# A change to a kernel

A Trainium2 kernel in raw Bass. Each change is traced through the code before it is run; then its result is given, and at the end why.

## The inputs

From the reference program:

~~~python
kernel_name = 'mk_xattn_ffn_d1_seqx_r8_073fe8'
~~~

The reference program's inputs, by name, type and shape:

~~~text
x: float32 [8, 128, 256]
ctx_512: float32 [8, 128, 64]
L0_xattn_Wq: float32 [256, 256]
L0_xattn_Wkv_expand: float32 [512, 64]
L0_xattn_Wout: float32 [256, 256]
L0_ffn_gate_weight: float32 [8, 256]
L0_ffn_gate_lora_A: float32 [16, 256]
L0_ffn_gate_lora_B: float32 [8, 16]
L0_ffn_gate_up_proj: float32 [8, 256, 256]
L0_ffn_down_proj: float32 [8, 128, 256]
L0_ffn_gup_lora_A: float32 [8, 16, 256]
L0_ffn_gup_lora_B: float32 [8, 256, 16]
L0_ffn_down_lora_A: float32 [8, 16, 128]
L0_ffn_down_lora_B: float32 [8, 256, 16]
~~~

## The kernel

This version passes the check below. Parts that the changes do not touch are left out, as marked.

~~~python
import concourse.bass as bass
from concourse import mybir
from contextlib import ExitStack
F32 = mybir.dt.float32
F32R = mybir.dt.float32r
BF16 = mybir.dt.bfloat16
ALU = mybir.AluOpType
ACT = mybir.ActivationFunctionType
AX = mybir.AxisListType
def cross_attention_moe_kernel(nc, x, ctx_kv, Wq, Wkv, Wout, gate_w, gate_A, gate_B,
                               gate_up, down, gup_A, gup_B, down_A, down_B, out):
    P = 128
    B, S, H = x.shape
    L = ctx_kv.shape[2]
    HD = 16
    NH = H // HD
    E = gate_w.shape[0]
    R = gate_A.shape[0]
    I = down.shape[1]
    HC = H // P
    NT = B
    GT = 4
    NG = NT // GT
    GN = GT * P
    NC = NH // 4
    VW = HD + 1
    SLOTS_Q = (0, 0, 0, 1, 1, 2)
    SLOTS_K = (0, 1, 2, 0, 1, 0)
    NS = len(SLOTS_Q)
    KS = NS * HD
    KM = KS + 3
    SCALE = 0.25
    LORA = 2.0
    EPS = 1e-5
    MASKED = -2.0 ** 127
    ONE_ONE = 1.00193786621093750
    ORDER = (2, 3, 0, 1)
    ROUTER_AT = GT + 1
    HEAD_AT = lambda i: i % HC * (NH // HC) + i // HC
    NM = (HC + 1) * E // 2
    EARLY = 6
    MERGE_BANK = lambda n: (3, 3, 4, 6, 3, 4)[n] if n < EARLY else (4, 6)[n % 2]
    MERGE_STEPS = (NM - EARLY) // 2
    ctx = ExitStack()
    with ctx:
        def sb(name, shape, dt=F32):
            return ctx.enter_context(nc.sbuf_tensor(name, shape, dt))
        def sem(name):
            return ctx.enter_context(nc.semaphore(name))
# ... lines 50 to 80 left out
        dn_hi = sb("dn_hi", [P, E, H], F32R)
        probsT = sb("probsT", [P, 2, NH, P])
        q_st = sb("q_st", [KM, 3, NH, P], BF16)
        k_st = sb("k_st", [KM, 3, NH, P], BF16)
        v_sb = sb("v_sb", [P, NT, NH, VW])
        xT_hi = sb("xT_hi", [P, HC, NT * P], F32R)
        xT_lo = sb("xT_lo", [P, HC, NT * P], F32R)
# ... lines 88 to 94 left out
        minus_half = sb("minus_half", [P, NT])
        m_sb = sb("m_sb", [P, 2, NH])
        m_rest = sb("m_rest", [P, NH])
        m_parts = sb("m_parts", [P, 3, NH], BF16)
        mT = sb("mT", [3 * NH, P], BF16)
        oT_sb = sb("oT_sb", [P, 4, P])
        r_den = sb("r_den", [P, NH])
        o_nat = sb("o_nat", [P, NH, HD])
        oT_hi = sb("oT_hi", [P, HC, P], F32R)
        oT_lo = sb("oT_lo", [P, HC, P], F32R)
# ... lines 105 to 120 left out
        w_parts = sb("w_parts", [P, GT, 3, E], BF16)
        wT = sb("wT", [3 * E, NG, GN], BF16)
        pick = sb("pick", [3 * E, E, P], BF16)
        dnA_bd = raw[:, :].rearrange("p (e n) -> p e n", e=E)
        with nc.sbuf_tensor("upA_bd", [P, E, H], F32) as upA_bd:
# ... lines 126 to 128 left out
        with ExitStack() as early:
            def sbe(name, shape, dt=F32):
                return early.enter_context(nc.sbuf_tensor(name, shape, dt))
# ... lines 132 to 137 left out
        qk_dram = nc.dram_tensor("qk_parts", (2, NT, 3, HD, NH // HC, HC, P), BF16, kind="Internal").ap()
        bank = [ctx.enter_context(nc.psum_tensor(f"bank{i}", [P, 512], F32)) for i in range(8)]
        X2_BANK = lambda t: (bank[7][:, HC * P:2 * HC * P] if t < NT - 1 else bank[5][:, 0:HC * P])\
            .rearrange("p (a n) -> p a n", a=HC)
        QK_BANK = lambda j: bank[(5, 6, 7, 2)[j]]
        QK_PART = lambda j, t: parts[:, j // HC, t, :, j % HC, :]
        def merge_slice(w_up, w_dn, n):
            if n < HC * E // 2:
                c, e0 = divmod(2 * n, E)
                return w_up[:, c, e0:e0 + 2, :]
            e0 = 2 * n - HC * E
            return w_dn[:, e0:e0 + 2, :]
# ... lines 150 to 154 left out
        def S_(name):
            if name not in made:
                made[name] = sem(name)
            return made[name]
# ... lines 159 to 166 left out
        def _(sp):
            for g in range(NG):
                if g == 0:
                    sp.dma_start(x_sb[:, 0:GT, :], x_v[:, 0:GT, :]).then_inc(ld["x0"], 16)
                    sp.dma_start(wkv_raw, wkv_v).then_inc(ld["wkv"], 16)
                    sp.dma_start(ctx_sb[:, :, :], ctx_v).then_inc(ld["ctx"], 16)
                    sp.dma_start(wq_raw, Wq.rearrange("(c p) h -> p c h", p=P)).then_inc(ld["wq"], 16)
                else:
                    sp.dma_start(x_sb[:, GT:NT, :], x_v[:, GT:NT, :]).then_inc(ld["x1"], 16)
            sp.dma_start(upA_raw[:, :], gup_A.rearrange("e r h -> (e r) h")).then_inc(ld["upA"], 16)
# ... lines 177 to 188 left out
            def write_parts(g, which):
                sp.wait_ge(S_("k_part3" if which else "q_part3"), HC * (g + 1))
                for t in range(3):
                    dst = qk_dram[which, g * GT:(g + 1) * GT, t].rearrange("t d h c n -> (d h) t (c n)")
                    sp.dma_start(dst, parts[:, which, t, :, :, :].rearrange("p t c n -> p t (c n)"))\
                        .then_inc(S_("k_written" if which else "q_written"), 16)
            def load_stack(b):
                if b >= 3:
# ... lines 197 to 203 left out
                for part, (first, count) in enumerate(((0, 3), (3, 2), (5, 1))):
                    src = qk_dram[0, b, part].rearrange("d h c n -> d (h c n)")[None].to_broadcast([count, HD, NH * P])
                    dst = q_st[first * HD:(first + count) * HD, b % 3, :, :].rearrange("p h n -> p (h n)")
                    sp.dma_start(dst, src).then_inc(stack_loaded[b % 3], 16)
            def load_max(b):
                sp.wait_ge(S_("mT_copied"), b + 1)
                sp.dma_start(q_st[KS:KM, b % 3, :, :], mT[:, :]).then_inc(m_loaded[b % 2], 16)
            write_parts(0, 1)
            write_parts(0, 0)
# ... lines 213 to 217 left out
            for b in range(NT):
                if b + 1 < NT:
                    load_max(b + 1)
                if b + 3 < NT:
                    load_stack(b + 3)
            for g in range(NG):
                for k in range(2):
                    sp.wait_ge(S_("out_ready"), 2 * g + k + 1)
                    t0 = g * GT + 2 * k
                    sp.dma_start(out_v[:, t0:t0 + 2, :], x_sb[:, t0:t0 + 2, :]).then_inc(S_("stored"), 16)
            sp.wait_ge(S_("stored"), 16 * 2 * NG)
        @block.gpsimd
        def _(pool):
            step = [0]
            def link(ins):
                step[0] += 1
                ins.then_inc(S_("pool_chain"), 1)
                pool.wait_ge(S_("pool_chain"), step[0])
# ... lines 236 to 240 left out
            def k_third_parts(g):
                for i in range(HC):
                    pool.wait_ge(S_("part2"), 4 * g + i + 1)
                    pool.tensor_tensor(QK_PART(ORDER[i], 2), rest[:, i, :].rearrange("p (t n) -> p t n", t=GT),
                                       QK_PART(ORDER[i], 1), ALU.subtract).then_inc(S_("k_part3"), 1)
            def normaliser(which, lo, hi, name, n):
                pool.wait_ge(S_(name), n)
                link(pool.tensor_scalar(var_eps[:, lo:hi], mv[:, which, lo:hi, 1], EPS, None, ALU.add))
                pool.tensor_tensor(rstd[:, which, lo:hi], var_eps[:, lo:hi], minus_half[:, lo:hi], ALU.pow)\
                    .then_inc(S_("rstd1_ready" if which == 0 else "rstd2_ready"), 1)
            pool.wait_ge(S_("ident_made"), 1)
            pool.memset(k_st[KS:KM, :, :, :].bitcast(F32), ONE_ONE).then_inc(S_("k_ones"), 1)
# ... lines 253 to 282 left out
            def merge_low(n):
                if n == 0:
                    pool.wait_ge(S_("k_written"), 16 * 3 * NG)
                    pool.wait_ge(S_("q_written"), 16 * 3 * NG)
                    pool.wait_ge(S_("k_part3"), 2 * NG)
                    pool.wait_ge(S_("q_part3"), 2 * NG)
                    pool.wait_ge(S_("v_proj"), 2 * NG)
                    pool.wait_ge(S_("q_proj"), 2 * NG)
                pool.wait_ge(S_("highs_ready"), n + 1)
                pool.tensor_tensor(merge_slice(up_lo, dn_lo, n), merge_slice(up_w, dn_w, n),
                                   merge_slice(up_hi, dn_hi, n).bitcast(F32), ALU.subtract).then_inc(S_("lows_ready"), 1)
# ... lines 294 to 306 left out
        def _(act):
            def high(out_, in_, done, scale=1.0):
                act.activation(out_, in_, ACT.Copy, scale=scale).then_inc(S_(done), 1)
            def first_part(g, i):
                j = ORDER[i]
                act.wait_ge(S_("q_proj" if j < HC else "k_proj"), HC * g + j % HC + 1)
                if g:
                    act.wait_ge(S_("q_written" if j < HC else "k_written"), 16 * 3 * g)
                high(QK_PART(j, 0), QK_BANK(j)[:, :].rearrange("p (t n) -> p t n", t=GT), "part1")
            def second_part(g, i):
                act.wait_ge(S_("rest_ready"), 4 * g + i + 1)
                high(QK_PART(ORDER[i], 1), rest[:, i, :].rearrange("p (t n) -> p t n", t=GT), "part2")
            act.wait_ge(S_("wkv_T"), 1)
# ... lines 320 to 323 left out
            for ic in range(HC):
                high(wqT_hi[:, ic, :].rearrange("p (a d h) -> p a h d", a=HC, d=HD),
                     bank[2][:, ic * H:(ic + 1) * H].rearrange("p (a h d) -> p a h d", a=HC, d=HD), "wq_hi_ready", SCALE)
            for g in range(NG):
                act.wait_ge(S_("c_T"), g + 1)
                if g:
# ... lines 330 to 332 left out
                for ic in range(HC):
                    act.wait_ge(S_("x_T"), HC * g + ic + 1)
                    high(xT_hi[:, ic, xT_src(g)], bank[ic][:, :], "xT_hi_ready")
                first_part(g, 0)
                first_part(g, 1)
                for k in range(2):
                    act.wait_ge(S_("v_proj"), 2 * g + k + 1)
                    t0 = g * GT + 2 * k
                    high(v_sb[:, t0:t0 + 2, :, 0:HD],
                         bank[3 + k][:, :].rearrange("p (t h d) -> p t h d", t=2, d=HD), "v_ready")
                second_part(g, 0)
                second_part(g, 1)
                if g == 1:
                    act.wait_ge(S_("wo_T"), 1)
                    high(woT_hi[:, :, :].rearrange("p a n -> p (a n)"), bank[0][:, :], "wo_hi_ready")
                    act.wait_ge(S_("wr_T"), 1)
                    act.wait_ge(S_("wr_zero"), 2)
                    high(wr_hi[:, :, 0:E], bank[1][:, 0:HC * E].rearrange("p (a e) -> p a e", a=HC), "wr_hi_ready")
                first_part(g, 2)
                first_part(g, 3)
                second_part(g, 2)
                second_part(g, 3)
                if g == 0:
                    act.wait_ge(S_("gb_T"), 1)
                    high(gbT[:, :], bank[3][0:R, 0:E], "gbT_ready", LORA)
            def merge_high(n):
                act.wait_ge(S_("merged"), n + 1)
                high(merge_slice(up_hi, dn_hi, n), merge_slice(up_w, dn_w, n), "highs_ready")
            def copy_logits(g, bk):
                act.wait_ge(S_("lgT_ready"), g + 1)
                high(lgT[:, :], bk[0:E, :], "lgT_copied")
            def exp_logits(g):
                act.wait_ge(S_("lsub_ready"), g + 1)
                act.activation(lexp[:, :, :], lsub[:, :, :], ACT.Exp).then_inc(S_("lexp_ready"), 1)
            def copy_weights(g, bk):
                act.wait_ge(S_("wT_ready"), g + 1)
                act.activation(wT[:, g, :], bk[0:3 * E, 0:GN // 2].bitcast(BF16), ACT.Copy).then_inc(S_("wT_copied"), 1)
            def mT_copy(b):
                act.wait_ge(S_("mT_ready"), b + 1)
                if b:
                    act.wait_ge(m_loaded[(b - 1) % 2], 16 * ((b - 1) // 2 + 1))
                act.activation(mT[:, :], bank[5][0:3 * NH, 0:P // 2].bitcast(BF16), ACT.Copy).then_inc(S_("mT_copied"), 1)
            def exp_chunk(b, c):
                act.wait_ge(S_("sT_ready"), NC * b + c + 1)
                if b >= 2 and c == 0:
                    act.wait_ge(S_("pv_done"), b - 1)
                act.activation(probsT[:, b % 2, 4 * c:4 * c + 4, :].rearrange("p h n -> p (h n)"),
                               bank[2 + c % 2][:, :], ACT.Exp).then_inc(S_("exp_done"), 1)
            def silu_step(n):
                act.wait_ge(S_("gate_ready"), n + 1)
                if n >= 2:
                    act.wait_ge(S_("gated_ready"), n - 1)
                act.activation(silu[:, n % 2, :], bank[n % 2][:, :], ACT.Silu).then_inc(S_("silu_ready"), 1)
            def x2T_high(t):
                act.wait_ge(S_("x2_T"), t + 1)
                high(xT_hi[:, :, t * P:(t + 1) * P], X2_BANK(t), "x2T_hi")
            for n in range(EARLY // 2):
                merge_high(n)
            mT_copy(0)
            for b in range(NT + 1):
                if b < NT:
                    exp_chunk(b, 0)
                    exp_chunk(b, 1)
                if b == 0:
                    for n in range(EARLY // 2, EARLY):
                        merge_high(n)
                if b == NT:
                    copy_weights(0, bank[4])
                if b >= 2:
                    x2T_high(b - 2)
                if b == NT:
                    silu_step(1)
                if b < NT:
                    exp_chunk(b, 2)
                    exp_chunk(b, 3)
                if 1 <= b <= NT:
                    act.wait_ge(S_("o_T"), b)
                    if b >= 2:
                        act.wait_ge(S_("o_out"), b - 1)
                    high(oT_hi[:, :, :].rearrange("p a n -> p (a n)"), bank[6][:, 0:HC * P], "oT_hi_ready")
                if b < MERGE_STEPS:
                    merge_high(EARLY + 2 * b)
                if b < NT:
                    if b + 1 < NT:
                        mT_copy(b + 1)
                    act.wait_ge(S_("pv_done"), b + 1)
                    if b:
                        act.wait_ge(S_("on_ready"), b)
                    high(oT_sb[:, :, :].rearrange("p a n -> p (a n)"), bank[4][:, :], "oT_copied")
                if b < MERGE_STEPS:
                    merge_high(EARLY + 2 * b + 1)
                if b == NT - 1:
                    act.wait_ge(S_("lows_ready"), NM)
                    silu_step(0)
                if b == ROUTER_AT:
                    copy_logits(0, bank[6])
                if b == ROUTER_AT + 1:
                    exp_logits(0)
            for n in range(NG * E):
                k = n % 2
                act.wait_ge(S_("h_ready"), n + 1)
                if n >= 2:
                    act.wait_ge(S_("down_done"), n - 1)
                high(h_hi[:, k, :], h_f[:, k, :], "h_hi_ready")
                if n + 2 < NG * E:
                    silu_step(n + 2)
                if n == 0:
                    x2T_high(NT - 1)
                if n == 2:
                    copy_logits(1, bank[5])
                if n == 3:
                    exp_logits(1)
                if n == 5:
                    copy_weights(1, bank[5])
        @block.vector
        def _(dve):
            step = [0]
            def link(ins):
                step[0] += 1
                ins.then_inc(S_("dve_chain"), 1)
                dve.wait_ge(S_("dve_chain"), step[0])
            def low(out_, in_, hi, done, scale=1.0):
                dve.scalar_tensor_tensor(out=out_, in0=in_, scalar=scale, in1=hi.bitcast(F32), op0=ALU.mult,
                                         op1=ALU.subtract).then_inc(S_(done), 1)
            def norm_stats(which, t, done, src=None):
                link(dve.bn_stats(stats[:, which, t, :], x_sb[:, t, :]))
                dve.bn_aggr(mv[:, which, t, :], stats[:, which, t, :]).then_inc(S_(done), 1)
            def normalise(which, t, out_, done):
                dve.tensor_scalar(out_, x_sb[:, t, :], mv[:, which, t, 0:1], rstd[:, which, t:t + 1],
                                  ALU.subtract, ALU.mult).then_inc(S_(done), 1)
            def normalise_group(g):
                dve.wait_ge(S_("rstd1_ready"), g + 1)
                if g:
                    dve.wait_ge(S_("x_T"), HC * g)
                for t in range(GT):
                    normalise(0, g * GT + t, xhat[:, t, :], "xhat_ready")
# ... lines 469 to 471 left out
            def group_stats(g):
                dve.wait_ge(ld[f"x{g}"], 16)
                for t in range(g * GT, (g + 1) * GT):
                    norm_stats(0, t, "mv1_ready")
            def input_lows(g):
                dve.wait_ge(S_("cT_hi"), g + 1)
                low(cT[L:P, :], bank[4][L:P, :], cT[L:P, :], "cT_lo")
                for ic in range(HC):
                    dve.wait_ge(S_("xT_hi_ready"), HC * g + ic + 1)
                    low(xT_lo[:, ic, xT_src(g)], bank[ic][:, :], xT_hi[:, ic, xT_src(g)], "xT_lo_ready")
            def remainder(g, i):
                j = ORDER[i]
                dve.wait_ge(S_("part1"), 4 * g + i + 1)
                if g:
                    if i < HC:
                        dve.wait_ge(S_("k_part3"), HC * (g - 1) + i + 1)
                    else:
                        dve.wait_ge(S_("q_part3"), HC * (g - 1) + i - HC + 1)
                dve.tensor_tensor(rest[:, i, :].rearrange("p (t n) -> p t n", t=GT),
                                  QK_BANK(j)[:, :].rearrange("p (t n) -> p t n", t=GT), QK_PART(j, 0), ALU.subtract)\
                    .then_inc(S_("rest_ready"), 1)
            def q_third_part(g, i):
                dve.wait_ge(S_("part2"), 4 * g + i + 1)
                dve.tensor_tensor(QK_PART(ORDER[i], 2), rest[:, i, :].rearrange("p (t n) -> p t n", t=GT),
                                  QK_PART(ORDER[i], 1), ALU.subtract).then_inc(S_("q_part3"), 1)
            def merge(n):
                if n == 0:
                    dve.wait_ge(ld["up"], 32)
                if n == HC * E // 2:
                    dve.wait_ge(ld["dn"], 16)
                dve.wait_ge(S_("lora_product"), n + 1)
                w = merge_slice(up_w, dn_w, n)
                dve.tensor_tensor(w, bank[MERGE_BANK(n)][:, :].rearrange("p (e n) -> p e n", e=2), w, ALU.add)\
                    .then_inc(S_("merged"), 1)
            group_stats(0)
            dve.wait_ge(S_("wkv_hi_ready"), 2)
# ... lines 508 to 543 left out
            remainder(1, 3)
            for n in range(1, EARLY // 2):
                merge(n)
            def max_chunk(b, c):
                dve.wait_ge(S_("s_ready"), NC * b + c + 1)
                dve.reduce_max(m_sb[:, b % 2, 4 * c:4 * c + 4], bank[c % 2][:, :].rearrange("p (h n) -> p h n", h=4), AX.X)\
                    .then_inc(S_("max_done"), 1)
            def max_parts(b):
                m = m_sb[:, b % 2, :]
                dve.wait_ge(S_("max_done"), NC * (b + 1))
                if b:
                    dve.wait_ge(S_("mT_ready"), b)
                link(dve.tensor_scalar(m_parts[:, 0, :], m, -1.0, None, ALU.mult))
                link(dve.scalar_tensor_tensor(out=m_rest[:, :], in0=m, scalar=-1.0, in1=m_parts[:, 0, :],
                                              op0=ALU.mult, op1=ALU.subtract))
                link(dve.tensor_copy(m_parts[:, 1, :], m_rest[:, :]))
                dve.tensor_tensor(m_parts[:, 2, :], m_rest[:, :], m_parts[:, 1, :], ALU.subtract)\
                    .then_inc(S_("m_parts_ready"), 1)
            def route_logits(g):
                dve.wait_ge(S_("lg_ready"), g + 1)
                link(dve.tensor_copy(lg[:, :, :], bank[5][:, 0:GT * E].rearrange("p (t e) -> p t e", e=E)))
                link(dve.reduce_max(lmax[:, :], lg[:, :, :], AX.X))
                dve.tensor_tensor(lsub[:, :, :], lg[:, :, :], lmax[:, :, None].to_broadcast([P, GT, E]), ALU.subtract)\
                    .then_inc(S_("lsub_ready"), 1)
            def route_choose(g):
                other = lg[:, :, None, :].to_broadcast([P, GT, E, E])
                mine = lg[:, :, :, None].to_broadcast([P, GT, E, E])
                link(dve.tensor_tensor(above[:, :, :, :], other, mine, ALU.is_gt))
                link(dve.tensor_tensor(equal[:, :, :, :], other, mine, ALU.is_equal))
                link(dve.tensor_tensor(equal[:, :, :, :], equal[:, :, :, :],
                                       earlier[:, None, :, :].to_broadcast([P, GT, E, E]), ALU.mult))
                link(dve.tensor_tensor(above[:, :, :, :], above[:, :, :, :], equal[:, :, :, :], ALU.add))
                link(dve.reduce_sum(rank[:, :, :], above[:, :, :, :], AX.X))
                link(dve.tensor_scalar(chosen[:, :, :], rank[:, :, :], 1.5, None, ALU.is_lt))
            def route_weights(g):
                dve.wait_ge(S_("lexp_ready"), g + 1)
                link(dve.tensor_tensor(lpick[:, :, :], lexp[:, :, :], chosen[:, :, :], ALU.mult))
                link(dve.reduce_sum(lsum[:, :], lpick[:, :, :], AX.X))
                link(dve.reciprocal(linv[:, :], lsum[:, :]))
                link(dve.tensor_tensor(wts[:, :, :], lpick[:, :, :], linv[:, :, None].to_broadcast([P, GT, E]), ALU.mult))
                link(dve.tensor_copy(w_parts[:, :, 0, :], wts[:, :, :]))
                link(dve.tensor_tensor(w_rest[:, :, :], wts[:, :, :], w_parts[:, :, 0, :], ALU.subtract))
                link(dve.tensor_copy(w_parts[:, :, 1, :], w_rest[:, :, :]))
                dve.tensor_tensor(w_parts[:, :, 2, :], w_rest[:, :, :], w_parts[:, :, 1, :], ALU.subtract)\
                    .then_inc(S_("w_parts_ready"), 1)
            def add_residual(g):
                dve.wait_ge(S_("down_done"), (g + 1) * E)
                for k in range(2):
                    t0 = g * GT + 2 * k
                    dve.tensor_tensor(x_sb[:, t0:t0 + 2, :], bank[6 + k][:, :].rearrange("p (t n) -> p t n", t=2),
                                      x_sb[:, t0:t0 + 2, :], ALU.add).then_inc(S_("out_ready"), 1)
            def gate(n):
                k = n % 2
                if n == 0:
                    dve.wait_ge(S_("lows_ready"), NM)
                dve.wait_ge(S_("silu_ready"), n + 1)
                dve.wait_ge(S_("up_ready"), n + 1)
                dve.tensor_tensor(gated[:, k, :], bank[2 + k][:, :], silu[:, k, :], ALU.mult).then_inc(S_("gated_ready"), 1)
            def weigh(n):
                k = n % 2
                dve.wait_ge(S_("gated_ready"), n + 1)
                dve.wait_ge(S_("weight_ready"), n + 1)
                dve.tensor_tensor(h_f[:, k, :], bank[4][:, :], gated[:, k, :], ALU.mult).then_inc(S_("h_ready"), 1)
            for c in range(NC):
                max_chunk(0, c)
            max_parts(0)
            max_chunk(1, 0)
            max_chunk(1, 1)
            max_chunk(1, 2)
            q_third_part(1, 2)
            q_third_part(1, 3)
            for n in range(EARLY // 2, EARLY):
                merge(n)
            dve.wait_ge(S_("router_consts"), 1)
            def x2_normalise(t):
                dve.wait_ge(S_("rstd2_ready"), t + 1)
                if t:
                    dve.wait_ge(S_("x2_T"), t)
                normalise(1, t, x2hat[:, :], "x2hat_ready")
            def x2T_low(t):
                dve.wait_ge(S_("x2T_hi"), t + 1)
                low(xT_lo[:, :, t * P:(t + 1) * P], X2_BANK(t), xT_hi[:, :, t * P:(t + 1) * P], "x2T_lo")
            for b in range(NT + 1):
                if b + 1 < NT:
                    max_chunk(b + 1, 3)
                    max_parts(b + 1)
                if b >= 2:
                    x2_normalise(b - 2)
                if b == NT:
                    gate(0)
                if 1 <= b <= NT:
                    dve.wait_ge(S_("on_ready"), b)
                    on = bank[5][:, :].rearrange("p (h w) -> p h w", h=NH)
                    link(dve.reciprocal(r_den[:, :], on[:, :, HD]))
                    dve.tensor_tensor(o_nat[:, :, :], on[:, :, 0:HD], r_den[:, :, None].to_broadcast([P, NH, HD]), ALU.mult)\
                        .then_inc(S_("o_nat_ready"), 1)
                if b + 2 < NT:
                    max_chunk(b + 2, 0)
                if b < MERGE_STEPS:
                    merge(EARLY + 2 * b)
                if b >= 2:
                    x2T_low(b - 2)
                if 1 <= b <= NT:
                    dve.wait_ge(S_("oT_hi_ready"), b)
                    low(oT_lo[:, :, :].rearrange("p a n -> p (a n)"), bank[6][:, 0:HC * P],
                        oT_hi[:, :, :].rearrange("p a n -> p (a n)"), "oT_lo_ready")
                if b + 2 < NT:
                    max_chunk(b + 2, 1)
                if 1 <= b <= NT:
                    t = b - 1
                    if b == ROUTER_AT + 2:
                        route_choose(0)
                    if b == NT:
                        weigh(0)
                    dve.wait_ge(S_("o_out"), b)
                    link(dve.tensor_tensor(x_sb[:, t, :], bank[7][:, 0:H], x_sb[:, t, :], ALU.add))
                    norm_stats(1, t, "mv2_ready")
                if b < MERGE_STEPS:
                    merge(EARLY + 2 * b + 1)
                if b + 2 < NT:
                    max_chunk(b + 2, 2)
                if b == ROUTER_AT + 1:
                    route_logits(0)
                if b == ROUTER_AT + 2:
                    route_weights(0)
            for n in range(NG * E):
                g, e = divmod(n, E)
                k = n % 2
                if n:
                    weigh(n)
                if n + 1 < NG * E:
                    gate(n + 1)
                if n == 1:
                    x2T_low(NT - 1)
                if n == E:
                    add_residual(0)
                dve.wait_ge(S_("h_hi_ready"), n + 1)
                dve.tensor_tensor(h_lo[:, k, :], h_f[:, k, :], h_hi[:, k, :].bitcast(F32), ALU.subtract)\
                    .then_inc(S_("h_lo_ready"), 1)
                if n == 0:
                    x2_normalise(NT - 1)
                if n == 3:
                    route_logits(1)
                    route_choose(1)
                if n == 4:
                    route_weights(1)
            add_residual(1)
        @block.tensor
        def _(pe):
            def products(out_, pairs, done=None, start=True, stop=True, **kw):
                for i, (a, m) in enumerate(pairs):
                    last = pe.matmul(out_, a, m, start=start and i == 0, stop=stop and i == len(pairs) - 1, **kw)
                if done:
                    last.then_inc(S_(done), 1)
            def transpose_twice(out_, in_):
                pe.transpose(out_[0:L, :], in_, ident[:, :])
                return pe.matmul(out_[L:P, :], in_, ident[:, :], start=True, stop=True)
# ... lines 701 to 705 left out
            def context_T(g):
                if g == 0:
                    pe.wait_ge(ld["ctx"], 16)
                else:
                    pe.wait_ge(S_("v_ready"), 2 * g)
                for t in range(GT):
                    last = transpose_twice(bank[4][:, t * P:(t + 1) * P], ctx_sb[:, g * GT + t, :])
                last.then_inc(S_("c_T"), 1)
            def x_T(g):
                pe.wait_ge(S_("xhat_ready"), GT * (g + 1))
                if g:
                    pe.wait_ge(S_("xT_lo_ready"), HC * g)
                for ic in range(HC):
                    for t in range(GT):
                        last = pe.transpose(bank[ic][:, t * P:(t + 1) * P], xhat[:, t, ic * P:(ic + 1) * P], ident[:, :])
                    last.then_inc(S_("x_T"), 1)
            def kv_proj(g):
# ... lines 723 to 727 left out
                if g:
                    pe.wait_ge(S_("rest_ready"), 4 * g)
                    pe.wait_ge(S_("v_ready"), 2 * g)
                for oc in range(HC):
                    cols = slice(oc * P, (oc + 1) * P)
                    products(QK_BANK(HC + oc)[:, :], [(wkv_hi[:, cols], cT[:, :]), (wkv_lo[:, cols], cT[:, :])], "k_proj")
                if g:
                    pe.wait_ge(S_("merged"), 1)
                for k in range(2):
                    for t in range(2):
                        tok = slice((2 * k + t) * P, (2 * k + t + 1) * P)
                        products(bank[3 + k][:, t * H:(t + 1) * H],
                                 [(cT[:, tok], wkv_hi[:, H:2 * H]), (cT[:, tok], wkv_lo[:, H:2 * H])],
                                 "v_proj" if t else None)
            def q_proj(g):
                pe.wait_ge(S_("xT_lo_ready"), HC * (g + 1))
                for oc in range(HC):
                    cols = slice(oc * P, (oc + 1) * P)
                    products(QK_BANK(oc)[:, :],
                             [(w[:, ic, cols], xt[:, ic, xT_src(g)]) for ic in range(HC)
                              for w, xt in ((wqT_hi, xT_hi), (wqT_hi, xT_lo), (wqT_lo, xT_hi))], "q_proj")
            pe.wait_ge(ld["wq"], 16)
            for ic in range(HC):
                for oc in range(HC):
                    last = pe.transpose(bank[2][:, ic * H + oc * P:ic * H + (oc + 1) * P],
                                        wq_raw[:, oc, ic * P:(ic + 1) * P], ident[:, :])
            last.then_inc(S_("wq_T"), 1)
            context_T(0)
            x_T(0)
            kv_proj(0)
            q_proj(0)
            x_T(1)
            context_T(1)
            pe.wait_ge(ld["gate"], 48)
            pe.wait_ge(S_("v_ready"), 2)
            pe.transpose(bank[3][0:R, 0:E], gb_raw[:, :], ident[0:E, 0:E]).then_inc(S_("gb_T"), 1)
            pe.wait_ge(S_("gbT_ready"), 1)
            pe.wait_ge(ld["upB"], 32)
            pe.wait_ge(ld["dnB"], 32)
            for k, b_raw in enumerate((upB_raw, dnB_raw)):
                for c in range(HC):
                    last = pe.transpose(bank[3][:, k * H + c * P:k * H + (c + 1) * P],
                                        b_raw[:, c, :, :].rearrange("p e r -> p (e r)"), ident[:, :])
            last.then_inc(S_("lora_T"), 1)
            def lora_product(n):
                if n == 0:
                    pe.wait_ge(S_("lora_ready"), 1)
                    pe.wait_ge(S_("upA_spread"), 1)
                if n == 1:
                    pe.wait_ge(S_("v_ready"), 2 * NG)
                if n == 3:
                    pe.wait_ge(S_("rest_ready"), 4 * NG)
                if EARLY // 2 < n <= EARLY + 1:
                    pe.wait_ge(S_("merged"), (2, 3, 6, 4)[n - EARLY // 2 - 1])
                if n == HC * E // 2:
                    pe.wait_ge(S_("dnA_spread"), 1)
                for k in range(2):
                    out_ = bank[MERGE_BANK(n)][:, k * H:(k + 1) * H]
                    if n < HC * E // 2:
                        c, e0 = divmod(2 * n, E)
                        pair = (upA_bd[:, e0 + k, c * P:(c + 1) * P], loraBT[:, 0, :])
                    else:
                        pair = (dnA_bd[:, 2 * n - HC * E + k, :], loraBT[:, 1, :])
                    products(out_, [pair], "lora_product" if k else None)
            lora_product(0)
            kv_proj(1)
            pe.wait_ge(ld["wo"], 16)
            pe.wait_ge(S_("xT_lo_ready"), HC * NG)
            for ic in range(HC):
                for oc in range(HC):
                    last = pe.transpose(bank[0][:, ic * H + oc * P:ic * H + (oc + 1) * P],
                                        wo_raw[:, oc, ic * P:(ic + 1) * P], ident[:, :])
            last.then_inc(S_("wo_T"), 1)
            for ic in range(HC):
                products(bank[1][:, ic * E:(ic + 1) * E],
                         [(gw_raw[:, ic * P:(ic + 1) * P], ident[0:E, 0:E]), (ga_raw[:, ic * P:(ic + 1) * P], gbT[:, :])],
                         "wr_T" if ic else None)
            q_proj(1)
            for n in range(1, EARLY // 2):
                lora_product(n)
            def s_chunk(b, c):
                n = NC * b + c
                if c == 0:
                    pe.wait_ge(stack_loaded[b % 3], 16 * 6 * (b // 3 + 1))
                if b == 0 and c == 0:
                    pe.wait_ge(S_("wo_lo_ready"), 1)
                    pe.wait_ge(S_("wr_lo_ready"), 1)
                if n >= 2:
                    pe.wait_ge(S_("max_done"), n - 1)
                pe.matmul(bank[c % 2][:, :], ident_b[:, :], causal[:, :, :].rearrange("p h n -> p (h n)"),
                          start=True, stop=True, skip_group_check=True)
                for j in range(4):
                    h = 4 * c + j
                    last = pe.matmul(bank[c % 2][:, j * P:(j + 1) * P], q_st[0:KS, b % 3, h, :], k_st[0:KS, b % 3, h, :],
                                     start=False, stop=True, skip_group_check=True)
                last.then_inc(S_("s_ready"), 1)
            def sT_chunk(b, c):
                n = NC * b + c
                if c == 0:
                    pe.wait_ge(m_loaded[b % 2], 16 * (b // 2 + 1))
                if n == 1:
                    pe.wait_ge(S_("merged"), 5)
                if n >= 2:
                    pe.wait_ge(S_("exp_done"), n - 1)
                for j in range(4):
                    h = 4 * c + j
                    last = pe.matmul(bank[2 + c % 2][:, j * P:(j + 1) * P], k_st[0:KM, b % 3, h, :], q_st[0:KM, b % 3, h, :],
                                     start=True, stop=True)
                last.then_inc(S_("sT_ready"), 1)
            def max_T(b):
                if b == 0:
                    pe.wait_ge(S_("rest_ready"), 4 * NG)
                pe.wait_ge(S_("m_parts_ready"), b + 1)
                pe.transpose(bank[5][0:3 * NH, 0:P // 2].bitcast(BF16), m_parts[:, :, :].rearrange("p t h -> p (t h)"),
                             ident_b[:, :]).then_inc(S_("mT_ready"), 1)
            def lgT(g, bk):
                pe.wait_ge(S_("x2T_lo"), GT * (g + 1))
                products(bk[:, :], [(w[:, ic, :], xt[:, ic, xT_src(g)]) for ic in range(HC)
                                    for w, xt in ((wr_hi, xT_hi), (wr_hi, xT_lo), (wr_lo, xT_hi))], "lgT_ready")
            def lg_T(g):
                pe.wait_ge(S_("lgT_copied"), g + 1)
                for t in range(GT):
                    last = pe.transpose(bank[5][:, t * E:(t + 1) * E], lgT_rows[:, t * P:(t + 1) * P], ident[0:E, 0:E])
                last.then_inc(S_("lg_ready"), 1)
            def w_T(g, bk):
                pe.wait_ge(S_("w_parts_ready"), g + 1)
                for t in range(GT):
                    last = pe.transpose(bk[0:3 * E, t * P // 2:(t + 1) * P // 2].bitcast(BF16),
                                        w_parts[:, t, :, :].rearrange("p k e -> p (k e)"), ident_b[:, :])
                last.then_inc(S_("wT_ready"), 1)
            def gate_up_half(n, half, done):
                g, e = divmod(n, E)
                cols = slice(half * I, (half + 1) * I)
                products(bank[2 * half + n % 2][:, :],
                         [(w[:, ic, e, cols], xt[:, ic, xT_src(g)]) for ic in range(HC)
                          for w, xt in ((up_hi, xT_hi), (up_hi, xT_lo), (up_lo, xT_hi))], done)
            def gate_step(n):
                if n >= 2:
                    pe.wait_ge(S_("silu_ready"), n - 1)
                gate_up_half(n, 0, "gate_ready")
            def up_step(n):
                if n >= 2:
                    pe.wait_ge(S_("gated_ready"), n - 1)
                gate_up_half(n, 1, "up_ready")
            def weight_step(n):
                g, e = divmod(n, E)
                if e == 0:
                    pe.wait_ge(S_("wT_copied"), g + 1)
                if n:
                    pe.wait_ge(S_("h_ready"), n)
                products(bank[4][:, :], [(pick[:, e, :], wT[:, g, :])], "weight_ready")
            def down_step(n):
                g, e = divmod(n, E)
                k = n % 2
                pe.wait_ge(S_("h_lo_ready"), n + 1)
                if n == 0:
                    pe.wait_ge(S_("mv2_ready"), NT)
                    pe.wait_ge(S_("x2T_lo"), NT - 1)
                if e == 0 and g:
                    pe.wait_ge(S_("out_ready"), 2 * g)
                for t in range(GT):
                    tok = slice(t * P, (t + 1) * P)
                    for i, (a, w) in enumerate(((h_hi, dn_hi), (h_hi, dn_lo), (h_lo, dn_hi))):
                        last = pe.matmul(bank[6 + t // 2][:, (t % 2) * H:(t % 2 + 1) * H], a[:, k, tok], w[:, e, :],
                                         start=e == 0 and t % 2 == 0 and i == 0, stop=e == E - 1 and i == 2,
                                         skip_group_check=True)
                last.then_inc(S_("down_done"), 1)
            pe.wait_ge(S_("causal_made"), 1)
            pe.wait_ge(S_("k_ones"), 1)
            pe.wait_ge(S_("v_ones"), 1)
            for c in range(NC):
                s_chunk(0, c)
            s_chunk(1, 0)
            max_T(0)
            s_chunk(1, 1)
            s_chunk(1, 2)
            for n in range(EARLY // 2, EARLY):
                lora_product(n)
            def x2_T(t):
                pe.wait_ge(S_("x2hat_ready"), t + 1)
                for ic in range(HC):
                    last = pe.transpose(X2_BANK(t)[:, ic, :], x2hat[:, ic * P:(ic + 1) * P], ident[:, :])
                last.then_inc(S_("x2_T"), 1)
            for b in range(NT + 1):
                if b + 1 < NT:
                    s_chunk(b + 1, 3)
                if b == NT:
                    pe.wait_ge(S_("exp_done"), NC * NT)
                    up_step(0)
                    up_step(1)
                if b < NT:
                    sT_chunk(b, 0)
                if b < NT:
                    sT_chunk(b, 1)
                if 1 <= b <= NT:
                    pe.wait_ge(S_("oT_copied"), b)
                    if b < NT:
                        pe.wait_ge(S_("mT_copied"), b + 1)
                    if b == ROUTER_AT + 2:
                        pe.wait_ge(S_("lsub_ready"), 1)
                    for c in range(4):
                        last = pe.transpose(bank[5][:, c * P:(c + 1) * P], oT_sb[:, c, :], ident[:, :])
                    last.then_inc(S_("on_ready"), 1)
                if b + 2 < NT:
                    s_chunk(b + 2, 0)
                if b < MERGE_STEPS:
                    lora_product(EARLY + 2 * b)
                if b == NT:
                    w_T(0, bank[4])
                if b >= 2:
                    x2_T(b - 2)
                if b == NT:
                    weight_step(0)
                if b < NT:
                    sT_chunk(b, 2)
                    sT_chunk(b, 3)
                if 1 <= b <= NT:
                    pe.wait_ge(S_("o_nat_ready"), b)
                    if b == ROUTER_AT + 1:
                        pe.wait_ge(S_("lgT_copied"), 1)
                    if b <= MERGE_STEPS:
                        pe.wait_ge(S_("merged"), EARLY + 2 * b)
                    for ic in range(HC):
                        last = pe.transpose(bank[6][:, ic * P:(ic + 1) * P],
                                            o_nat[:, :, :].rearrange("p h d -> p (h d)")[:, ic * P:(ic + 1) * P], ident[:, :])
                    last.then_inc(S_("o_T"), 1)
                if b + 1 < NT:
                    max_T(b + 1)
                if b + 2 < NT:
                    s_chunk(b + 2, 1)
                if b == NT - 1:
                    pe.wait_ge(S_("lows_ready"), NM)
                    pe.wait_ge(S_("max_done"), NC * NT)
                    gate_step(0)
                if 1 <= b <= NT:
                    pe.wait_ge(S_("oT_lo_ready"), b)
                    if b >= 2:
                        pe.wait_ge(S_("x2T_lo"), b - 1)
                    products(bank[7][:, 0:H], [(a[:, ic, :], w[:, ic, :]) for ic in range(HC)
                                               for a, w in ((oT_hi, woT_hi), (oT_hi, woT_lo), (oT_lo, woT_hi))], "o_out")
                if b == NT - 1:
                    gate_step(1)
                if b == ROUTER_AT:
                    lgT(0, bank[6])
                if b < MERGE_STEPS:
                    lora_product(EARLY + 2 * b + 1)
                if b + 2 < NT:
                    s_chunk(b + 2, 2)
                if b < NT:
                    if b < MERGE_STEPS:
                        pe.wait_ge(S_("merged"), EARLY + 2 * b + 1)
                    for i in range(NH):
                        if i % 4 == 0:
                            pe.wait_ge(S_("probs_ready"), NC * b + i // 4 + 1)
                        if i == 0 and b:
                            pe.wait_ge(S_("oT_copied"), b)
                        h = HEAD_AT(i)
                        c, j = divmod(h, 4)
                        last = pe.matmul(bank[4][32 * j:32 * j + VW, c * P:(c + 1) * P], v_sb[:, b, h, :],
                                         probsT[:, b % 2, i, :], start=True, stop=True)
                    last.then_inc(S_("pv_done"), 1)
                if b == ROUTER_AT + 1:
                    pe.wait_ge(S_("mT_copied"), b + 2)
                    lg_T(0)
            for n in range(NG * E):
                if n + 2 < NG * E:
                    gate_step(n + 2)
                    up_step(n + 2)
                if n + 1 < NG * E and n != E - 1:
                    weight_step(n + 1)
                down_step(n)
                if n == E - 1:
                    weight_step(n + 1)
                if n == 0:
                    x2_T(NT - 1)
                if n == 1:
                    lgT(1, bank[5])
                if n == 2:
                    lg_T(1)
                if n == 4:
                    w_T(1, bank[5])
_INS = ["x", "ctx_512", "L0_xattn_Wq", "L0_xattn_Wkv_expand", "L0_xattn_Wout", "L0_ffn_gate_weight",
        "L0_ffn_gate_lora_A", "L0_ffn_gate_lora_B", "L0_ffn_gate_up_proj", "L0_ffn_down_proj",
        "L0_ffn_gup_lora_A", "L0_ffn_gup_lora_B", "L0_ffn_down_lora_A", "L0_ffn_down_lora_B"]
_OUT = ((8, 128, 256), "float32")
def kernel(**inputs):
    import numpy as _np
    import concourse.bacc as _bacc
    from concourse import mybir as _mybir
    from concourse.bass_utils import run_bass_kernel_spmd as _run
    nc = _bacc.Bacc("TRN2", target_bir_lowering=False, num_devices=1)
    arrays, args = {}, []
    for name in _INS:
        a = _np.ascontiguousarray(inputs[name])
        arrays[f"in_{name}"] = a
        args.append(nc.dram_tensor(f"in_{name}", a.shape, _mybir.dt.from_np(a.dtype), kind="ExternalInput").ap())
    args.append(nc.dram_tensor("out_0", _OUT[0], _mybir.dt.from_np(_np.dtype(_OUT[1])), kind="ExternalOutput").ap())
    cross_attention_moe_kernel(nc, *args)
    r = _run(nc, [arrays], core_ids=[0])
    return r.results[0]["out_0"]
~~~

## The check

Each version is built for the chip and then run in the instruction-level simulator with its race detector on. The run must end, and the outputs must be finite and agree with the reference within bounds. A version can fail by a data race, a semaphore race, a deadlock, NaN or inf, wrong values, a read of memory that it has not written, or a refusal by the build. The simulator fills memory that was never written with NaN and refuses most reads of bytes that still belong to an earlier tile. The race detector takes semaphore waits and drains, with what follows from them, as order. Queue order serves between TensorE's matmuls and transposes, except in the row-tile case below; on another engine it does not order a compute instruction's write after an earlier compute instruction's read, whatever the distance. It also counts as data races, when nothing orders them, two engines on one PSUM bank and 32-partition quadrant, reads included; two matmuls from different row tiles of one tiling mode into one bank and quadrant; and two Pool instructions in which different Q7 cores both read or both write the same 16 partitions, the cores being counted from each operand's start partition. A wait on an engine's compute instruction covers its earlier compute instructions. Most reads of SBUF or PSUM bytes last written under another tensor's name are refused, padding included.

## Change 1, to the kernel above

~~~diff
--- before.py
+++ after.py
@@ -371,7 +371,7 @@
                 act.wait_ge(S_("mT_ready"), b + 1)
                 if b:
                     act.wait_ge(m_loaded[(b - 1) % 2], 16 * ((b - 1) // 2 + 1))
-                act.activation(mT[:, :], bank[5][0:3 * NH, 0:P // 2].bitcast(BF16), ACT.Copy).then_inc(S_("mT_copied"), 1)
+                act.activation(mT[:, :], bank[6][0:3 * NH, HC * P:HC * P + P // 2].bitcast(BF16), ACT.Copy).then_inc(S_("mT_copied"), 1)
             def exp_chunk(b, c):
                 act.wait_ge(S_("sT_ready"), NC * b + c + 1)
                 if b >= 2 and c == 0:
@@ -396,6 +396,8 @@
                 if b == 0:
                     for n in range(EARLY // 2, EARLY):
                         merge_high(n)
+                if b + 1 < NT:
+                    mT_copy(b + 1)
                 if b == NT:
                     copy_weights(0, bank[4])
                 if b >= 2:
@@ -413,8 +415,6 @@
                 if b < MERGE_STEPS:
                     merge_high(EARLY + 2 * b)
                 if b < NT:
-                    if b + 1 < NT:
-                        mT_copy(b + 1)
                     act.wait_ge(S_("pv_done"), b + 1)
                     if b:
                         act.wait_ge(S_("on_ready"), b)
@@ -637,8 +637,6 @@
                     link(dve.reciprocal(r_den[:, :], on[:, :, HD]))
                     dve.tensor_tensor(o_nat[:, :, :], on[:, :, 0:HD], r_den[:, :, None].to_broadcast([P, NH, HD]), ALU.mult)\
                         .then_inc(S_("o_nat_ready"), 1)
-                if b + 2 < NT:
-                    max_chunk(b + 2, 0)
                 if b < MERGE_STEPS:
                     merge(EARLY + 2 * b)
                 if b >= 2:
@@ -647,6 +645,8 @@
                     dve.wait_ge(S_("oT_hi_ready"), b)
                     low(oT_lo[:, :, :].rearrange("p a n -> p (a n)"), bank[6][:, 0:HC * P],
                         oT_hi[:, :, :].rearrange("p a n -> p (a n)"), "oT_lo_ready")
+                if b + 2 < NT:
+                    max_chunk(b + 2, 0)
                 if b + 2 < NT:
                     max_chunk(b + 2, 1)
                 if 1 <= b <= NT:
@@ -776,7 +776,9 @@
                 if n == 1:
                     pe.wait_ge(S_("v_ready"), 2 * NG)
                 if n == 3:
-                    pe.wait_ge(S_("rest_ready"), 4 * NG)
+                    pe.wait_ge(S_("mT_copied"), 1)
+                if n == EARLY + 1:
+                    pe.wait_ge(S_("mT_copied"), 2)
                 if EARLY // 2 < n <= EARLY + 1:
                     pe.wait_ge(S_("merged"), (2, 3, 6, 4)[n - EARLY // 2 - 1])
                 if n == HC * E // 2:
@@ -837,8 +839,14 @@
             def max_T(b):
                 if b == 0:
                     pe.wait_ge(S_("rest_ready"), 4 * NG)
+                if b > 1:
+                    pe.wait_ge(S_("oT_lo_ready"), b - 1)
+                if 0 < b <= MERGE_STEPS:
+                    pe.wait_ge(S_("merged"), EARLY + 2 * (b - 1) if b > 1 else 4)
+                if b == ROUTER_AT + 2:
+                    pe.wait_ge(S_("lgT_copied"), 1)
                 pe.wait_ge(S_("m_parts_ready"), b + 1)
-                pe.transpose(bank[5][0:3 * NH, 0:P // 2].bitcast(BF16), m_parts[:, :, :].rearrange("p t h -> p (t h)"),
+                pe.transpose(bank[6][0:3 * NH, HC * P:HC * P + P // 2].bitcast(BF16), m_parts[:, :, :].rearrange("p t h -> p (t h)"),
                              ident_b[:, :]).then_inc(S_("mT_ready"), 1)
             def lgT(g, bk):
                 pe.wait_ge(S_("x2T_lo"), GT * (g + 1))
@@ -921,15 +929,13 @@
                     sT_chunk(b, 1)
                 if 1 <= b <= NT:
                     pe.wait_ge(S_("oT_copied"), b)
-                    if b < NT:
-                        pe.wait_ge(S_("mT_copied"), b + 1)
                     if b == ROUTER_AT + 2:
                         pe.wait_ge(S_("lsub_ready"), 1)
                     for c in range(4):
                         last = pe.transpose(bank[5][:, c * P:(c + 1) * P], oT_sb[:, c, :], ident[:, :])
                     last.then_inc(S_("on_ready"), 1)
-                if b + 2 < NT:
-                    s_chunk(b + 2, 0)
+                if b + 1 < NT:
+                    max_T(b + 1)
                 if b < MERGE_STEPS:
                     lora_product(EARLY + 2 * b)
                 if b == NT:
@@ -943,17 +949,13 @@
                     sT_chunk(b, 3)
                 if 1 <= b <= NT:
                     pe.wait_ge(S_("o_nat_ready"), b)
-                    if b == ROUTER_AT + 1:
-                        pe.wait_ge(S_("lgT_copied"), 1)
-                    if b <= MERGE_STEPS:
-                        pe.wait_ge(S_("merged"), EARLY + 2 * b)
+                    pe.wait_ge(S_("mT_copied"), min(b + 2, NT))
                     for ic in range(HC):
                         last = pe.transpose(bank[6][:, ic * P:(ic + 1) * P],
                                             o_nat[:, :, :].rearrange("p h d -> p (h d)")[:, ic * P:(ic + 1) * P], ident[:, :])
                     last.then_inc(S_("o_T"), 1)
-                if b + 1 < NT:
-                    max_T(b + 1)
                 if b + 2 < NT:
+                    s_chunk(b + 2, 0)
                     s_chunk(b + 2, 1)
                 if b == NT - 1:
                     pe.wait_ge(S_("lows_ready"), NM)
@@ -987,7 +989,6 @@
                                          probsT[:, b % 2, i, :], start=True, stop=True)
                     last.then_inc(S_("pv_done"), 1)
                 if b == ROUTER_AT + 1:
-                    pe.wait_ge(S_("mT_copied"), b + 2)
                     lg_T(0)
             for n in range(NG * E):
                 if n + 2 < NG * E:
~~~

### Trace

1. The hunks, in order.
- `mT_copy` reads `bank[6][0:48, 256:320]` instead of bank 5 (NH=16, HC*P=256).
- ACT: `mT_copy(b+1)` moves from before the `pv_done` wait to just after `exp_chunk(b,1)` and the early `merge_high`s.
- DVE: `max_chunk(b+2,0)` moves behind `merge(EARLY+2b)`, `x2T_low` and `low(oT_lo)`.
- PE `lora_product`: n==3 waits `mT_copied` 1 instead of `rest_ready` 8; n==7 adds `mT_copied` 2.
- PE `max_T`: new waits on `oT_lo_ready`, `merged`, `lgT_copied`; output in bank 6.
- PE main loop: the `mT_copied` wait before the bank 5 transposes goes; `max_T(b+1)` takes the place of `s_chunk(b+2,0)`, which goes after the o_T block; the o_T block loses its `lgT_copied` and `merged` waits and gains `mT_copied >= min(b+2, NT)`; `lg_T(0)` loses its `mT_copied` wait.

2. Constants. NT=8, GT=4, HC=2, NH=16, NC=4, E=8 from `_OUT` and the code's shape pattern: pick [3E,...] and NM=(HC+1)*E/2=12 if E=8, so MERGE_STEPS=3. The name's "r8" may be the LoRA rank; `b_raw ... "p e r -> p (e r)"` transposed through a 128-wide identity into P rows needs E*R=128, so E=8 goes with R=16, or E=16 with R=8. `bank[6 + k]` in `add_residual` does not settle E. `for n in range(NG * E)` with `n==5` fits either. For E=16, NM=24 and MERGE_STEPS=9, which would run `merge` at b=8, after `act.wait_ge(lows_ready, NM)` at b=7; that would deadlock the passing code. So E=8, MERGE_STEPS=3, ROUTER_AT=5.

3. MERGE_BANK: n=0..5 give 3,3,4,6,3,4; n=6,8,10 give bank 4; n=7,9,11 give bank 6. Bank 6 users are then q/k part (j=1), lora 3, mT, lora 7, 9, 11, o_T, lgT(0), down.

4. Pre-loop order on PE: s(0,0..3), s(1,0), max_T(0), s(1,1), s(1,2), lora 3, 4, 5. Does `max_T(0)` write bank 6 while q_proj(1)'s data is being read? `rest_ready >= 8` covers the remainders, and each follows its ACT `part1`. This closes. Lora 3 then waits `mT_copied` 1: ACT runs merge_high(0..2), then mT_copy(0), needing only max_T(0). The removed `rest_ready` wait is still covered by the earlier one in `max_T(0)`, and lora 3 overwrites mT(0) only after its copy.

5. Progress of DVE before the loop: max_chunk(0,*), max_parts(0), max_chunk(1,0..2), q_third_part, merge 3,4,5. All feeders are issued by PE before its loop. `merge(3)` needs lora 3, whose waits are mT_copied 1 and merged 2. No cycle.

6. PE trip b=0: s(1,3) waits max_done 5 (n=7 asks 6), available. sT(0,0) needs m_loaded for mT(0); sT(0,1) needs merged 5. The o block is skipped. `max_T(1)`: b=1, no oT_lo wait; merged >= 4 means merge(3) has read bank 6. ACT's merge_high reads SBUF, not the bank. m_parts_ready 2: DVE trip 0 does max_chunk(1,3), max_parts(1); the latter waits max_done 8 and mT_ready 1. Fine. Then lora 6 in bank 4 waits merged 6 (tuple index 6-3-1=2, value 6); DVE has merge(5) before its loop. sT(0,2), sT(0,3) wait exp_done 1 and 2. Then s(2,0): n=8, max_done 7, s(2,1) max_done 8, both reached. Lora 7: mT_copied 2 and merged (index 3) 4.

7. Does ACT reach mT_copy(1) at trip 0? Its order is exp(0,0), exp(0,1), merge_high 3..5, mT_copy(1), exp 2,3. It needs mT_ready 2, i.e. max_T(1), issued before sT(0,2). It also needs m_loaded[0] >= 16: SP load_max(0) after mT_copied 1. The lines between SP's write_parts and its loop are left out, but the old code waited on the same value. load_max(1) then waits mT_copied 2. It writes slot 1 of q_st; no reader. For load_max(b+1), slot (b+1)%3 rows KS:KM were last read by sT of b-2, and now the load may start earlier, after mT_copied b+2.

8. Is that write ordered after sT(b-2,3)? mT_copied b+2 follows max_T(b+1), issued on PE in trip b after sT(b,1), and a compute instruction's completion covers its engine's earlier compute instructions. Hence sT(b-2,*) is done. The stack load for slot b%3 (`load_stack(b+3)`) has its waits left out; it follows load_max(b+1) in SP order. Its printed predecessor is now satisfied earlier: mT_copied b+2 formerly followed max_T(b+1) after sT(b,3). load_stack(b+3) overwrites slot b%3, read by sT(b,2) and sT(b,3). Its own unseen lines begin under `if b >= 3`; seven lines, likely covering reads of both kinds. Those deciding lines are left out and cannot be judged.

9. DVE trip 0: max(1,3), parts(1), merge(6), max(2,0), max(2,1), merge(7), max(2,2). PE supplies lora 6 before s(2,0): matches. Then s(2,1), lora 7, s(2,2) waits max_done 9 (n=10), which is max(2,0): available. PV(0) waits merged 7.

10. Trip 1: s(2,3) waits max_done 10. sT(1,*) needs m_loaded[1]. on_T waits oT_copied 1. Was the bank 5 reader protected by the removed mT wait? mT no longer lives in bank 5. Other readers of bank 5 are DVE's on of the prior trip (PE waited o_nat_ready b-1 before) and `route_logits(0)`, covered by the lsub_ready 1 wait. Bank 5 at first use, last remainder: rest_ready via max_T(0). Closed. max_T(2): oT_lo_ready 1. DVE produces oT_lo_ready 1 in trip 1, after `oT_hi_ready 1`, which needs o_T 1.

11. Which trip issues o_T 1? PE's o block at trip b=1 comes AFTER max_T(b+1)=max_T(2) in that same trip. The guard reads `if b > 1: wait oT_lo_ready, b - 1` inside max_T with parameter b=2, giving 1. So PE at trip 1 waits for oT_lo_ready 1, while o_T 1 is incremented only in trip 1's later block. Checking producers: `"oT_lo_ready"` comes only from DVE's `low(oT_lo...)`, which waits `oT_hi_ready >= 1`; ACT's `high(oT_hi...)` waits `o_T >= 1`; `o_T` comes only from PE after `o_nat_ready 1`. The PE loop at b=0 skips that block by `if 1 <= b <= NT`.

12. Is the call really the parameter 2? In the loop, `if b + 1 < NT: max_T(b + 1)`, so loop trip 1 gives max_T(2), and `pe.wait_ge(S_("oT_lo_ready"), b - 1)` asks 1. oT_lo_ready is 0 then. PE stalls ahead of its own producer. ACT stalls at mT_copy(2) on mT_ready 3, and DVE at oT_hi_ready 1. The ring closes on every schedule.

13. Remaining places, briefly. `merged` in max_T(2) asks 8: DVE has merge(7) in trip 0, fine. max_T(7) (loop trip 6) asks lgT_copied 1, from ROUTER_AT=5: supplied. The o block's mT_copied min(b+2,8) matches max_T(b+1).

14. Forecast: DVE, ACT and PE form a ring in trip 1 through oT_lo_ready, oT_hi_ready and o_T, with no other increment to break it. It needs no race timing, and no certain earlier fault was found; the early SP stack load in step 8 is only a question. The run should stop without finishing.

Verdict before the run: it deadlocks (chance of passing: 3 in 100).

### Result

The version deadlocked.

~~~text
DeadlockException: Deadlock detected!
simulate(): machine quiescent with 17 timeline(s) still parked — deadlock:
  core 0 I-124: parked on SemWait { wait: SyncWait { sync_type: semaphore, id: 122, ant_name: Some("mT_copied"), wait_mode: sem_ge_imm, wait_value: Some(3), wait_reg: None }, receive_overhead_ns: 0 }
  core 0 I-1631: parked on SemWait { wait: SyncWait { sync_type: semaphore, id: 202, ant_name: Some("oT_lo_ready"), wait_mode: sem_ge_imm, wait_value: Some(1), wait_reg: None }, receive_overhead_ns: 12 }
  core 0 I-259: parked on SemWait { wait: SyncWait { sync_type: semaphore, id: 139, ant_name: Some("exp_done"), wait_mode: sem_ge_imm, wait_value: Some(7), wait_reg: None }, receive_overhead_ns: 35 }
  core 0 I-481: parked on SemWait { wait: SyncWait { sync_type: semaphore, id: 166, ant_name: Some("mT_ready"), wait_mode: sem_ge_imm, wait_value: Some(3), wait_reg: None }, receive_overhead_ns: 4 }
  core 0 I-900: parked on SemWait { wait: SyncWait { sync_type: semaphore, id: 195, ant_name: Some("lora_product"), wait_mode: sem_ge_imm, wait_value: Some(9), wait_reg: None }, receive_overhead_ns: 7 }
[cut]
~~~

## Trying a fix

Steps 11 and 12 found this fault: I-1631 is parked on `oT_lo_ready` 1, the wait inside `max_T(2)`, and I-481 on `mT_ready` 3. The repair must ask for the last finished trip's read, so the count is `b - 2`, needed only from `b > 2`.

~~~diff
--- before.py
+++ after.py
@@ -840,6 +840,6 @@
                 if b == 0:
                     pe.wait_ge(S_("rest_ready"), 4 * NG)
-                if b > 1:
-                    pe.wait_ge(S_("oT_lo_ready"), b - 1)
+                if b > 2:
+                    pe.wait_ge(S_("oT_lo_ready"), b - 2)
                 if 0 < b <= MERGE_STEPS:
                     pe.wait_ge(S_("merged"), EARLY + 2 * (b - 1) if b > 1 else 4)
~~~

At `max_T(b)` the newest `o_T` already issued is number b - 2, so its readers can finish and the ring opens. The bank 6 reads stay ordered: `oT_lo_ready` b - 2 covers both `oT_hi` and `oT_lo`, and `m_parts_ready` covers the earlier merges on DVE. The `merged` counts 4, 8 and 10 are reachable. The remaining risk is the left-out waits of `load_stack`, which now runs after an earlier `load_max`; that weighs little. Chance of passing: 87 in 100.

The patched version passed the check.

The run confirms that `b - 2` from `b > 2` opens the ring and that no race or second deadlock was hidden; the patched version was not run on a chip. It cures the fault and gives up no part of the change. The wait adds no order beyond `m_parts_ready`, which VectorE raises for `b` after the `low` of trip b - 2, so "must" in the try is too strong: deleting the wait would leave the same order. The forecast's remark on `load_stack` rests on left-out lines.

## Why change 1 failed

The rule comes from the code's waits and increments: a wait in `max_T(b)`, called in loop trip b - 1, may not ask for an increment whose producer chain needs something that PE issues only after that call. Before the change `max_T(b + 1)` wrote bank 5 and followed `o_nat_ready` b, which ended the reads of that bank. In bank 6, `merge(11)` has no `merged` 12 wait before `max_T(4)`, but `m_parts_ready` 5 follows it on VectorE. A chip would hang too (not run): the Trainium skill's debugging page names unsatisfiable semaphore waits as a hang.

The trace in hindsight. The forecast was right, by the real cause; steps 11 and 12 decided it. Step 12 is false in "DVE at oT_hi_ready 1": VectorE parks earlier, at `merge(8)`, on `lora_product` 9. Step 5 is false in "lora 3, whose waits are mT_copied 1 and merged 2": `EARLY // 2 < n` excludes 3, so of the two it has only `mT_copied` 1; `merged` 2 belongs to `lora_product(4)`. Step 6 is false in "s(1,3) waits max_done 5": as its own bracket says, n=7 asks 6. Step 8 rested on the left-out lines of `load_stack`; the patched version keeps that order and the check accepts it, which settles nothing for a chip.

To carry over. When a wait moves into a helper called with b + 1, substitute the real argument and confirm that every link of the awaited increment's producer chain that sits on the same queue is issued before that call; when lowering the count, recheck what the higher count also covered.
